# A change to a kernel

A Trainium2 kernel in Tile. Each change is traced through the code before it is run; then its result is given, and at the end why.

## The kernel

This version passes the check below. Parts that the changes do not touch are left out, as marked.

~~~python
from contextlib import ExitStack
import concourse.bass as bass
import concourse.tile as tile
from concourse import mybir
from concourse.masks import make_identity
from concourse._compat import with_exitstack
F32 = mybir.dt.float32
BF16 = mybir.dt.bfloat16
AF = mybir.ActivationFunctionType
ALU = mybir.AluOpType
AX = mybir.AxisListType
HEADS = 8
DH = 64
EPS = 1e-5
FMAX = 3.4028234663852886e38
RND = 12582912.0
GROUP = 4
CAPS = (192,) * 8 + (128,) * 8
F8 = mybir.dt.float8e4
def order_batches(ctx, tc, sh, mask, x, context):
    nc = tc.nc
    P = 128
    B, J = mask.shape
    S = x.shape[1]
    NJ = 6
    TJ = J // NJ
    const = sh.const
    sel = ctx.enter_context(tc.tile_pool(name="sel", bufs=1))
    ps = ctx.enter_context(tc.tile_pool(name="ps_sel", bufs=1, space=bass.MemoryType.PSUM))
    m8 = sel.tile([B, J], mask.dtype, name="m8")
    nc.sync.dma_start(m8, mask)
    m = sel.tile([B, J], BF16, name="m")
    def numbers(tile, pattern, base, step):
        nc.gpsimd.iota(
            tile, pattern=pattern, base=base, channel_multiplier=step, allow_small_or_imprecise_dtypes=True
        )
    number = sel.tile([B, 1], F32, name="number")
    numbers(number, [[0, 1]], 0, 1)
    across = sel.tile([B, B], F32, name="across")
    numbers(across, [[1, B]], 0, 0)
    number_of = sel.tile([B, P], F32, name="number_of")
    numbers(number_of, [[0, P]], 0, 1)
    spread_no = sel.tile([P, 4, 8], F32, name="spread_no")
    start = sel.tile([P, B], F32, name="start")
    numbers(start, [[-S, B]], 0, 0)
    at = sel.tile([P, 4, 8], F32, name="at_token")
    numbers(at, [[7 * P, 4], [P, 8]], 0, 1)
    def spread(dst, src, first, second):
        by4 = src.rearrange("p (g s) -> p g s", s=4)
        first.tensor_copy(
            dst.rearrange("p g (s two) -> p g s two", two=2), by4.unsqueeze(3).to_broadcast([P, 4, 4, 2])
        )
        first.tensor_copy(dst[96:128, :, 1:2], by4[96:128, :, 1:2])
        first.tensor_copy(dst[64:128, :, 3:4], by4[64:128, :, 2:3])
        second.tensor_copy(dst[32:64, :, 5:6], by4[32:64, :, 3:4])
        second.tensor_copy(dst[64:128, :, 5:6], by4[64:128, :, 3:4])
    sh.place = const.tile([P, 256], BF16, name="place")
    sh.place_f = const.tile([P, 320], BF16, name="place_f")
    spread(spread_no, start, nc.gpsimd, nc.gpsimd)
    nc.gpsimd.tensor_tensor(at, at, spread_no, ALU.add)
    tri = sel.tile([TJ, TJ], BF16, name="tri")
# ... lines 62 to 65 left out
    sh.one = one = const.tile([TJ, TJ], BF16, name="one")
    nc.gpsimd.memset(one, 1.0)
    cap = sel.tile([1, B], F32, name="cap")
    nc.gpsimd.memset(cap[:, :8], CAPS[0] + 0.5)
    nc.gpsimd.memset(cap[:, 8:], CAPS[8] + 0.5)
    kept = sel.tile([B, 1], F32, name="kept_of")
# ... lines 72 to 77 left out
    key = sel.tile([B, 1], F32, name="key")
    nc.vector.scalar_tensor_tensor(key, kept, float(B), number, ALU.mult, ALU.add)
    diag = sel.tile([B, B], F32, name="diag")
    nc.vector.tensor_scalar(diag, sh.ident[:B, :B], key, None, ALU.mult)
    pk = ps.tile([B, B], F32, name="pk")
    nc.tensor.matmul(pk, lhsT=sh.ones[:B, :B], rhs=diag, start=True, stop=True)
    above = sel.tile([B, B], F32, name="above")
    nc.vector.tensor_scalar(above, pk, key, None, ALU.is_gt)
    rank = sel.tile([B, 1], F32, name="rank")
    nc.vector.tensor_reduce(rank, above, AX.X, ALU.add)
    perm = sel.tile([B, B], F32, name="perm")
    nc.vector.tensor_scalar(perm, across, rank, None, ALU.is_equal)
    kept_bc = sel.tile([B, P], F32, name="kept_bc")
    nc.vector.tensor_scalar(kept_bc, sh.ones[:B, :], kept, None, ALU.mult)
    perm16 = sel.tile([B, B], BF16, name="perm16")
    nc.gpsimd.tensor_copy(perm16, perm)
    po = ps.tile([P, 2, B], F32, name="po")
    nc.tensor.matmul(po[:, 0, :], lhsT=kept_bc, rhs=perm, start=True, stop=True)
    nc.tensor.matmul(po[:, 1, :], lhsT=number_of, rhs=perm, start=True, stop=True)
    pm = ps.tile([P, NJ, B], F32, name="pm")
    for n in range(NJ):
        nc.tensor.matmul(pm[:TJ, n, :], lhsT=m[:, n * TJ : (n + 1) * TJ], rhs=perm16, start=True, stop=True)
    mT = sel.tile([TJ, NJ, B], BF16, name="mT")
    nc.scalar.copy(mT, pm[:TJ])
    pc = ps.tile([P, NJ, B], F32, name="pc")
    nc.tensor.matmul(pc[:TJ], lhsT=tri, rhs=mT, start=True, stop=False)
    for k in range(1, NJ):
        nc.tensor.matmul(pc[:TJ, k:, :], lhsT=one, rhs=mT[:, : NJ - k, :], start=False, stop=(k == NJ - 1))
    sh.upto = const.tile([TJ, NJ, B], F32, name="upto")
    nc.scalar.copy(sh.upto, pc[:TJ])
    sh.slots = const.tile([P, 2, B], F32, name="slots")
    nc.vector.tensor_copy(sh.slots, po)
    odd = sel.tile([1, 2, B], F32, name="odd")
    nc.vector.tensor_tensor(odd[:, 0, :], sh.slots[0:1, 0, :], cap, ALU.is_gt)
    nc.vector.tensor_scalar(odd[:, 1, :], sh.slots[0:1, 0, :], 0.5, None, ALU.is_lt)
    odds = sel.tile([1, 1], F32, name="odds")
    nc.vector.tensor_reduce(odds, odd, AX.XY, ALU.add)
    n_odd = const.tile([1, 1], mybir.dt.int32, name="n_odd")
    nc.vector.tensor_copy(n_odd, odds)
    sh.first = const.tile([P, B], F32, name="first")
    nc.scalar.activation(sh.first, sh.slots[:, 1, :], AF.Copy, scale=float(J))
    where = sel.tile([P, 4, 8], F32, name="where")
    spread(where, sh.slots[:, 1, :], nc.vector, nc.gpsimd)
    sh.token = const.tile([P, 4, 8], mybir.dt.int32, name="token")
# ... lines 122 to 129 left out
    sh.n_odd = nc.values_load(n_odd[0:1, 0:1], min_val=0, max_val=2 * B)
# ... lines 131 to 133 left out
def flamingo_gated_kernel(
# ... lines 135 to 143 left out
    w_v: bass.AP,
    w_o: bass.AP,
    b_o: bass.AP,
    w1: bass.AP,
# ... lines 148 to 151 left out
):
    nc = tc.nc
    P = 128
    D = x.shape[2]
    C = context.shape[2]
    FF = w1.shape[0]
    ND, NC, NF = D // P, C // P, FF // P
    sh = Shared()
    sh.FF, sh.D = FF, D
    sh.const = const = ctx.enter_context(tc.tile_pool(name="const", bufs=1))
    sh.w1_dram, sh.w2_dram = w1, w2
    sh.ident = const.tile([P, P], F32, name="ident")
    sh.ident16 = const.tile([P, P], BF16, name="ident16")
    sh.ones = const.tile([P, P], F32, name="ones")
    sh.mhalf = const.tile([P, 2], F32, name="mhalf")
    sh.wk = const.tile([P, NC, D], F32, name="wk_sb")
    sh.wv = const.tile([P, NC, D], F32, name="wv_sb")
    sh.wq = const.tile([P, ND, D], F32, name="wq_sb")
    sh.wo = const.tile([P, ND, D], F32, name="wo_sb")
    sh.w1T = const.tile([P, ND, FF], F8, name="w1T")
    sh.w2T = const.tile([P, NF, D], F8, name="w2T")
    sh.bo = const.tile([P, D], F32, name="bo_bc")
    sh.b1 = const.tile([P, FF], F32, name="b1_bc")
    sh.b2 = const.tile([P, D], F32, name="b2_bc")
    sh.tgates = const.tile([P, 2], F32, name="tgates")
    gates = const.tile([P, 2], F32, name="gates")
    nc.gpsimd.memset(sh.ones, 1.0)
    make_identity(nc, sh.ident)
    with ExitStack() as stage:
        order_batches(stage, tc, sh, mask, x, context)
    nc.vector.tensor_copy(sh.ident16, sh.ident)
    nc.gpsimd.memset(sh.mhalf, -0.5)
    nc.sync.dma_start(sh.wq, w_q.rearrange("(c p) i -> p c i", p=P))
    nc.sync.dma_start(sh.wk, w_k.rearrange("(c p) i -> p c i", p=P))
    nc.sync.dma_start(sh.wv, w_v.rearrange("(c p) i -> p c i", p=P))
    nc.sync.dma_start(gates[:, 0:1], g_xattn.partition_broadcast(P))
    nc.sync.dma_start(gates[:, 1:2], g_ffn.partition_broadcast(P))
    nc.scalar.activation(sh.tgates, gates, AF.Tanh)
    def late_loads():
        nc.sync.dma_start(sh.bo, b_o.partition_broadcast(P))
        nc.sync.dma_start(sh.b2, b2.partition_broadcast(P))
        nc.sync.dma_start(sh.wo, w_o.rearrange("(c p) i -> p c i", p=P))
        nc.sync.dma_start(sh.b1, b1.partition_broadcast(P))
    with tc.If(sh.n_odd == 0) as few:
        with ExitStack() as stage:
            compact_path(stage, tc, sh, x, context, out, late_loads)
    with few.Else():
        with ExitStack() as stage:
            late_loads()
            dense_path(stage, tc, sh, x, context, mask, out)
def ternary_weights(tc, sh, gen, evict):
    nc = tc.nc
    P = 128
    FF, D = sh.FF, sh.D
    w1, w2, w1T, w2T, ones, ident16, const = sh.w1_dram, sh.w2_dram, sh.w1T, sh.w2T, sh.ones, sh.ident16, sh.const
    inv_sw = []
    with tc.tile_pool(name="prep", bufs=2) as prep:
        NPC = 4
        W = FF * D // P // NPC
        for wi, wsrc in enumerate((w1, w2)):
            raws = []
            sums = const.tile([P, NPC], F32, name=f"wsums_{wi}")
            for k in range(NPC):
                raw = prep.tile([P, W], F32, tag="raw", name=f"raw_{wi}_{k}", bufs=6)
                rows = wsrc.shape[0] // NPC
                nc.sync.dma_start(
                    raw.rearrange("p (a d) -> p a d", d=wsrc.shape[1]),
                    wsrc[k * rows : (k + 1) * rows, :].rearrange("(a p) d -> p a d", p=P),
                )
                nc.vector.tensor_reduce(
                    sums[:, k : k + 1], raw, AX.X, ALU.add, apply_absolute_value=True
                )
                raws.append(raw)
            tot = const.tile([P, 1], F32, name=f"wtot_{wi}")
            nc.vector.tensor_reduce(tot, sums, AX.X, ALU.add)
            pt = gen([P, 1], F32, f"wtotp_{wi}")
            nc.tensor.matmul(pt, lhsT=ones, rhs=tot, start=True, stop=True)
            mean = const.tile([P, 1], F32, name=f"wmean_{wi}")
            nc.vector.tensor_scalar(mean, pt, 1.0 / (FF * D), 1e-5, ALU.mult, ALU.max)
            sw = const.tile([P, 1], F32, name=f"sw_{wi}")
            nc.vector.reciprocal(sw, mean)
            isw = const.tile([P, 1], F32, name=f"isw_{wi}")
            nc.vector.reciprocal(isw, sw)
            inv_sw.append(isw)
            for k in range(NPC):
                raw = raws[k]
                nc.vector.tensor_scalar(raw, raw, sw, -1.0, ALU.mult, ALU.max)
                nc.vector.tensor_scalar(raw, raw, 1.0, RND, ALU.min, ALU.add)
                wq16 = prep.tile([P, W], BF16, tag="wq16", name=f"wq16_{wi}_{k}")
                nc.scalar.activation(wq16, raw, AF.Copy, bias=-RND)
                if wi == 0:
                    for half in range(2):
                        pt = gen([P, 2, 4, P], BF16, f"w1p_{k}_{half}")
                        for dd in range(2):
                            for a in range(4):
                                at = a * D + (2 * half + dd) * P
                                nc.tensor.transpose(pt[:, dd, a, :], wq16[:, at : at + P], ident16)
                        evict(
                            w1T[:, 2 * half : 2 * half + 2, k * 4 * P : (k + 1) * 4 * P],
                            pt.rearrange("p d a f -> p d (a f)"),
                        )
                else:
                    for half in range(2):
                        pt = gen([P, 8, P], BF16, f"w2p_{k}_{half}")
                        for f in range(8):
                            at = (8 * half + f) * P
                            nc.tensor.transpose(pt[:, f, :], wq16[:, at : at + P], ident16)
                        evict(w2T[:, 8 * half : 8 * half + 8, k * P : (k + 1) * P], pt)
    return inv_sw
def dense_path(ctx, tc, sh, x, context, mask, out):
    nc = tc.nc
    P = 128
    B, S, D = x.shape
    _, J, C = context.shape
    FF = sh.FF
    NQ = 2
    TQ = S // NQ
    NJ = 6
    TJ = J // NJ
    JH = J // 2
    ND = D // P
    NC = C // P
    NF = FF // P
    NP = HEADS // 2
    NB = 512
    ident, ident16, mhalf = sh.ident, sh.ident16, sh.mhalf
    wk_sb, wv_sb, wq_sb, wo_sb, w1T, w2T = sh.wk, sh.wv, sh.wq, sh.wo, sh.w1T, sh.w2T
    bo_bc, b1_bc, b2_bc, tgates = sh.bo, sh.b1, sh.b2, sh.tgates
    bo_bc, b1_bc, b2_bc, tgates = bo_bc[:TQ], b1_bc[:TQ], b2_bc[:TQ], tgates[:TQ]
    pa = ctx.enter_context(tc.tile_pool(name="pa", bufs=1))
    ps_sim = ctx.enter_context(tc.tile_pool(name="ps_sim", bufs=2, space=bass.MemoryType.PSUM))
    ps_gen = ctx.enter_context(tc.tile_pool(name="ps_gen", bufs=3, space=bass.MemoryType.PSUM))
    ps_av = ctx.enter_context(tc.tile_pool(name="ps_av", bufs=1, space=bass.MemoryType.PSUM))
    turn = [0]
    def evict(dst, src):
        turn[0] += 1
        kind = {"saturate": False} if dst.dtype == F8 else {}
        if turn[0] % 2:
            nc.vector.tensor_copy(dst, src, **kind)
        else:
            nc.scalar.copy(dst, src, **kind)
    def gen(shape, dtype, name):
        return ps_gen.tile(shape, dtype, tag="gen", name=name)
    def load_context(b):
        ctx_sb = pa.tile([TJ, NJ, C], F32, tag="ctx", name=f"ctx_{b}")
        nc.sync.dma_start(ctx_sb, context[b].rearrange("(n p) c -> p n c", p=TJ))
        return ctx_sb
    ctx0 = load_context(0)
    live = {}
    def steps_context(b, ctx_sb=None):
        st = live.setdefault(b, {})
        def load():
            st["ctx"] = ctx_sb if ctx_sb is not None else load_context(b)
            st["ctxT"] = pa.tile([P, NC, J], F32, tag="ctxT", name=f"ctxT_{b}")
            st["kT"] = pa.tile([P, NP, J], F32, tag="kv", name=f"kT_{b}", bufs=3)
        def trans(c, h):
            pt = gen([P, JH], F32, f"ctxp_{b}_{c}_{h}")
            for n in range(3):
                nc.tensor.transpose(
                    pt[:, n * TJ : (n + 1) * TJ],
                    st["ctx"][:, 3 * h + n, c * P : (c + 1) * P],
                    ident[:TJ, :TJ],
                )
            evict(st["ctxT"][:, c, h * JH : (h + 1) * JH], pt)
        def keys(p, h):
            pk = gen([P, JH], F32, f"kp_{b}_{p}_{h}")
            for c in range(NC):
                nc.tensor.matmul(
                    pk,
                    lhsT=wk_sb[:, c, p * P : (p + 1) * P],
                    rhs=st["ctxT"][:, c, h * JH : (h + 1) * JH],
                    start=(c == 0),
                    stop=(c == NC - 1),
                )
            evict(st["kT"][:, p, h * JH : (h + 1) * JH], pk)
        steps = [load]
        steps += [lambda c=c, h=h: trans(c, h) for h in range(2) for c in range(NC)]
        steps += [lambda p=p, h=h: keys(p, h) for p in range(NP) for h in range(2)]
        return steps
    def values(b):
        st = live[b]
        v_sb = pa.tile([TJ, NJ, D], F32, tag="kv", name=f"v_{b}", bufs=3)
        for n in range(NJ):
            pv = gen([TJ, D], F32, f"vp_{b}_{n}")
            for c in range(NC):
                nc.tensor.matmul(
                    pv,
                    lhsT=st["ctxT"][:, c, n * TJ : (n + 1) * TJ],
                    rhs=wv_sb[:, c, :],
                    start=(c == 0),
                    stop=(c == NC - 1),
                )
            evict(v_sb[:, n, :], pv)
        st["v"] = v_sb
    for step in steps_context(0, ctx0):
        step()
    values(0)
    inv_sw = ternary_weights(tc, sh, gen, evict)
    pb = ctx.enter_context(tc.tile_pool(name="pb", bufs=1))
    def small(name, n=1):
        return pb.tile([TQ, n], F32, tag=f"s{n}", name=name, bufs=24 if n == 1 else 4)
    def rsqrt_into(dst, src, scale):
        nc.gpsimd.tensor_scalar(dst, src, scale, EPS, ALU.mult, ALU.add)
        nc.gpsimd.tensor_tensor(dst, dst, mhalf[:TQ, 0:1], ALU.pow)
    def layernorm(dst, src, name):
        stats = small(f"bs_{name}", 6)
        nc.vector.bn_stats(stats, src)
        mv = small(f"mv_{name}", 2)
        nc.vector.bn_aggr(mv, stats)
        rstd = small(f"rs_{name}")
        rsqrt_into(rstd, mv[:, 1:2], 1.0)
        nc.vector.tensor_scalar(dst, src, mv[:, 0:1], rstd, ALU.subtract, ALU.mult)
    def row(name):
        return pb.tile([TQ, D], F32, tag="row", name=name, bufs=4)
    def steps_query(b):
        st = live.setdefault(b, {})
        def load():
            st["y"] = []
            for q in range(NQ):
                y = pb.tile([TQ, D], F32, tag="y", name=f"y_{b}_{q}", bufs=2 * GROUP + 2)
                nc.sync.dma_start(y, x[b, q * TQ : (q + 1) * TQ, :])
                st["y"].append(y)
            mb = pb.tile([TQ, J], F32, tag="mask", name=f"mask_{b}", bufs=2)
            nc.gpsimd.dma_start(mb, mask[b].partition_broadcast(TQ))
            nc.gpsimd.tensor_scalar(mb, mb, -1.0, FMAX, ALU.add, ALU.mult)
            st["mask"] = mb
            st["qT"] = pb.tile([P, NP, S], F32, tag="qT", name=f"qT_{b}", bufs=2)
            st["xn"] = []
        def norm(q):
            xn = row(f"xn_{b}_{q}")
            layernorm(xn, st["y"][q], f"x_{b}_{q}")
            st["xn"].append(xn)
        def trans(q):
            if q == 0:
                st["xnT"] = pb.tile([P, ND, S], F32, tag="xnT", name=f"xnT_{b}", bufs=1)
            pt = gen([P, ND, TQ], F32, f"xnp_{b}_{q}")
            for d in range(ND):
                nc.tensor.transpose(
                    pt[:, d, :], st["xn"][q][:, d * P : (d + 1) * P], ident[:TQ, :TQ]
                )
            evict(st["xnT"][:, :, q * TQ : (q + 1) * TQ], pt)
        def query(p):
            pq = gen([P, S], F32, f"qp_{b}_{p}")
            for d in range(ND):
                nc.tensor.matmul(
                    pq,
                    lhsT=wq_sb[:, d, p * P : (p + 1) * P],
                    rhs=st["xnT"][:, d, :],
                    start=(d == 0),
                    stop=(d == ND - 1),
                )
            nc.scalar.mul(st["qT"][:, p, :], pq, DH**-0.5)
        steps = [load]
        steps += [lambda q=q: norm(q) for q in range(NQ)]
        steps += [lambda q=q: trans(q) for q in range(NQ)]
        steps += [lambda p=p: query(p) for p in range(NP)]
        return steps
    def scores(b, q, p):
        st = live[b]
        sims = [
            ps_sim.tile([TQ, 2, NB], F32, tag="sim", name=f"sim_{b}_{q}_{p}_{j}") for j in range(2)
        ]
        for h in range(2):
            for j in range(2):
                nc.tensor.matmul(
                    sims[j][:, h, :JH],
                    lhsT=st["qT"][j * DH : (j + 1) * DH, p, q * TQ : (q + 1) * TQ],
                    rhs=st["kT"][j * DH : (j + 1) * DH, p, h * JH : (h + 1) * JH],
                    start=True,
                    stop=True,
                )
        if p == 0:
            st["sum", q] = pb.tile([TQ, HEADS], F32, tag="sum", name=f"sum_{b}_{q}", bufs=3)
        probs = []
        for j in range(2):
            pr = pb.tile([TQ, J], F32, tag="p", name=f"p_{b}_{q}_{p}_{j}", bufs=4)
            nmax = small(f"nm_{b}_{q}_{p}_{j}")
            nc.vector.tensor_tensor_reduce(
                out=pr.rearrange("t (h k) -> t h k", h=2),
                in0=sims[j][:, :, :JH],
                in1=st["mask"].rearrange("t (h k) -> t h k", h=2),
                scale=-1.0,
                scalar=FMAX,
                op0=ALU.add,
                op1=ALU.min,
                accum_out=nmax,
            )
            h = 2 * p + j
            nc.scalar.activation(
                pr, pr, AF.Exp, bias=nmax, scale=-1.0, accum_out=st["sum", q][:, h : h + 1]
            )
            probs.append(pr)
        return probs
    def weighted(b, q, p, probs):
        st = live[b]
        pT = []
        for g in range(3):
# ... lines 449 to 454 left out
            t = pb.tile([TJ, 4, TQ], F32, tag="pT", name=f"pT_{b}_{q}_{p}_{g}", bufs=4)
            evict(t, pt)
            pT.append(t)
        if p == 0:
            st["av", q] = ps_av.tile([TQ, D], F32, tag="av", name=f"av_{b}_{q}")
# ... lines 460 to 470 left out
        if p == NP - 1:
            rec = pb.tile([TQ, HEADS], F32, tag="sum", name=f"rec_{b}_{q}", bufs=3)
# ... lines 473 to 481 left out
    def project(b, q):
        st = live[b]
# ... lines 484 to 488 left out
        xoT = pb.tile([P, ND, TQ], F32, tag="pT", name=f"xoT_{b}_{q}", bufs=4)
# ... lines 490 to 499 left out
    def quant_scales(src, ss, junk, n, isw, name):
        nc.scalar.activation(junk, src, AF.Square, accum_out=ss)
        amax = small(f"am_{name}")
        nc.vector.tensor_reduce(amax, src, AX.X, ALU.max, apply_absolute_value=True)
        r = small(f"r_{name}")
        rsqrt_into(r, ss, 1.0 / n)
# ... lines 506 to 514 left out
    def ffn_norm(b, q):
        nm = f"{b}_{q}"
        f = {}
        xn = row(f"fx_{nm}")
        layernorm(xn, live[b]["y"][q], f"f_{nm}")
        xq = pb.tile([TQ, D], BF16, tag="xq", name=f"xq_{nm}", bufs=2)
        r, sa, f["c1"] = quant_scales(xn, small(f"ss1_{nm}"), xq, D, inv_sw[0], f"1_{nm}")
        nc.vector.tensor_scalar(xn, xn, r, sa, ALU.mult, ALU.mult)
        nc.vector.tensor_scalar(xq, xn, RND, -RND, ALU.add, ALU.add)
        f["xq"] = xq
        return f
    def ffn_up(b, q, f):
# ... lines 527 to 530 left out
        xqT = pb.tile([P, ND, TQ], BF16, tag="xqT", name=f"xqT_{nm}", bufs=2)
        evict(xqT, pt)
        h = pa.tile([TQ, FF], F32, tag="kv", name=f"h_{nm}", bufs=3)
        for g in range(FF // (2 * NB)):
            ph = ps_sim.tile([TQ, 2, NB], F32, tag="sim", name=f"hp_{nm}_{g}")
            for i in range(2):
                at = (2 * g + i) * NB
                for d in range(ND):
# ... lines 539 to 544 left out
                    )
            cols = slice(2 * g * NB, 2 * (g + 1) * NB)
            nc.vector.scalar_tensor_tensor(
                h[:, cols], ph.rearrange("t i n -> t (i n)"), f["c1"], b1_bc[:, cols], ALU.mult, ALU.add
            )
        nc.scalar.activation(h, h, AF.Gelu)
        hq = pb.tile([TQ, FF], BF16, tag="hq", name=f"hq_{nm}", bufs=2)
# ... lines 552 to 556 left out
    def ffn_down(b, q, f):
        nm = f"{b}_{q}"
        hqT = pb.tile([P, NF, TQ], BF16, tag="hqT", name=f"hqT_{nm}", bufs=1)
        for g in range(NF // 8):
            pt = gen([P, 8, TQ], BF16, f"hqp_{nm}_{g}")
            for i in range(8):
                at = (8 * g + i) * P
                nc.tensor.transpose(pt[:, i, :], f["hq"][:, at : at + P], ident16[:TQ, :TQ])
            evict(hqT[:, 8 * g : 8 * g + 8, :], pt)
        po = gen([TQ, D], F32, f"fp_{nm}")
        for k in range(NF):
# ... lines 568 to 572 left out
        nc.vector.scalar_tensor_tensor(o, o, tgates[:, 1:2], live[b]["y"][q], ALU.mult, ALU.add)
        nc.sync.dma_start(out[b, q * TQ : (q + 1) * TQ, :], o)
    for step in steps_query(0):
        step()
    NU = NQ * NP
    for g0 in range(0, B, GROUP):
        batches = range(g0, g0 + GROUP)
        units = [(b, q, p) for b in batches for q in range(NQ) for p in range(NP)]
        probs = scores(*units[0])
        todo = []
        late = []
        for i, (b, q, p) in enumerate(units):
            if q == 0 and p == 0:
                if "v" not in live[b]:
                    values(b)
                todo = steps_context(b + 1) + steps_query(b + 1) if b + 1 < B else []
            u = q * NP + p
            n = -(-len(todo) // (NU - u))
            for step in todo[:n]:
                step()
            todo = todo[n:]
            after = scores(*units[i + 1]) if i + 1 < len(units) else None
            while late:
                project(*late.pop())
            weighted(b, q, p, probs)
            if p == NP - 1:
                late.append((b, q))
            probs = after
        while late:
            project(*late.pop())
        tiles = [(b, q) for b in batches for q in range(NQ)]
# ... lines 604 to 613 left out
def compact_path(ctx, tc, sh, x, context, out, late_loads):
    nc = tc.nc
    P = 128
    B, S, D = x.shape
    _, J, C = context.shape
    FF = sh.FF
    NQ = 2
    TQ = S // NQ
    NJ = 6
    TJ = J // NJ
    ND = D // P
    NC = C // P
    NF = FF // P
    NP = HEADS // 2
    NB = 512
    NTOK = B * S // P
    RING = 4 * S
# ... lines 631 to 634 left out
    pa = ctx.enter_context(tc.tile_pool(name="pa", bufs=1))
    ps_sim = ctx.enter_context(tc.tile_pool(name="ps_sim", bufs=2, space=bass.MemoryType.PSUM))
    ps_gen = ctx.enter_context(tc.tile_pool(name="ps_gen", bufs=4, space=bass.MemoryType.PSUM))
    load = {"v": 0.0, "s": 0.0}
    def evict(dst, src, cols):
        kind = {"saturate": False} if dst.dtype == F8 else {}
        v, s = 80 + 1.2 * cols, 90 + 1.0 * cols
        if load["v"] + v <= load["s"] + s:
            load["v"] += v
            nc.vector.tensor_copy(dst, src, **kind)
        else:
            load["s"] += s
            nc.scalar.copy(dst, src, **kind)
    def gen(shape, dtype, name):
        return ps_gen.tile(shape, dtype, tag="gen", name=name)
    def wide(shape, dtype, name):
        return ps_sim.tile(shape, dtype, tag="sim", name=name)
    def numbers(tile, pattern, base, step):
        nc.gpsimd.iota(
            tile, pattern=pattern, base=base, channel_multiplier=step, allow_small_or_imprecise_dtypes=True
        )
    def pow_half(dst):
        nc.gpsimd.tensor_tensor(dst, dst, sh.mhalf[:, : dst.shape[1]], ALU.pow)
    def small(name, n=2):
        return pa.tile([P, n], F32, tag=f"s{n}", name=name, bufs=24 if n == 2 else 6)
    def token(t):
        return sh.token[:, t // 7, t % 7 : t % 7 + 1]
    x_rows = x.rearrange("b s d -> (b s) d")
    out_rows = out.rearrange("b s d -> (b s) d")
    def fetch_x(dst, t):
        nc.gpsimd.indirect_dma_start(
            out=dst,
            out_offset=None,
            in_=x_rows,
            in_offset=bass.IndirectOffsetOnAxis(ap=token(t), axis=0),
            bounds_check=B * S - 1,
            oob_is_err=False,
        )
    live = [{} for _ in range(B + 1)]
    kctx = context.rearrange("b j c -> (b j) c")
    def select(s):
        st = live[s]
        nt = 2 if CAPS[s] > P else 1
        ind = pa.tile([TJ, NJ, 256], BF16, tag="ind", name=f"ind_{s}", bufs=1)
        for n in range(NJ):
# ... lines 680 to 693 left out
        keys = pa.tile([P, 2], I32, tag="keys", name=f"keys_{s}", bufs=3)
        nc.vector.tensor_scalar(
            keys[:, :nt], pi[:, :nt], float(J - 1), sh.first[:, s : s + 1], ALU.min, ALU.add
        )
        st["keys"] = keys
        mb = pa.tile([TQ, 320], F32, tag="mask", name=f"mask_{s}", bufs=1)
        nm = 320 if nt > 1 else P
        nc.vector.tensor_scalar(
            mb[:, :nm], sh.place_f[:TQ, :nm], sh.slots[:TQ, 0, s : s + 1], -FMAX, ALU.is_ge, ALU.mult
        )
        st["mask"] = mb
    def gather(s):
        st = live[s]
        nt = 2 if CAPS[s] > P else 1
        kept = pa.tile([P, 2, C], F32, tag="ctx", name=f"ctx_{s}", bufs=2)
        for t in range(nt):
            nc.gpsimd.indirect_dma_start(
                out=kept[:, t, :],
                out_offset=None,
                in_=kctx,
                in_offset=bass.IndirectOffsetOnAxis(ap=st["keys"][:, t : t + 1], axis=0),
                bounds_check=B * J - 1,
                oob_is_err=False,
            )
        st["ctx"] = kept
    v_rest = []
    for i in range(2):
        t = pa.tile([P, NP, 2, DH], F32, name=f"v_rest_{i}")
        nc.vector.memset(t, 0.0)
        v_rest.append(t)
    def context_pieces(s):
        st = live[s]
        cap = CAPS[s]
        nt = 2 if cap > P else 1
        def trans(c0, c1):
            if c0 == 0:
                st["ctxT"] = pa.tile([P, NC, 256], F32, tag="ctxT", name=f"ctxT_{s}", bufs=1)
                st["kT"] = pa.tile([P, NP, 320], F32, tag="kT", name=f"kT_{s}", bufs=2)
                st["v"] = pa.tile([P, D], F32, tag="v", name=f"v_{s}", bufs=2)
            pt = gen([P, c1 - c0, nt * P], F32, f"ctxp_{s}_{c0}")
            for c in range(c0, c1):
                for t in range(nt):
                    nc.tensor.transpose(
                        pt[:, c - c0, t * P : (t + 1) * P], st["ctx"][:, t, c * P : (c + 1) * P], ident
                    )
            evict(st["ctxT"][:, c0:c1, : nt * P], pt, (c1 - c0) * nt * P)
        def keys(p0):
            pk = gen([P, 2, cap], F32, f"kp_{s}_{p0}")
            for p in (p0, p0 + 1):
                for c in range(NC):
                    nc.tensor.matmul(
                        pk[:, p - p0, :],
                        lhsT=sh.wk[:, c, p * P : (p + 1) * P],
                        rhs=st["ctxT"][:, c, :cap],
                        start=(c == 0),
                        stop=(c == NC - 1),
                    )
            evict(st["kT"][:, p0 : p0 + 2, :cap], pk, 2 * cap)
            if cap > P:
                evict(st["kT"][DH:, p0 : p0 + 2, 192:], pk[DH:, :, :P], 2 * P)
        def values(t):
            pv = gen([P, D], F32, f"vp_{s}_{t}")
            for c in range(NC):
                nc.tensor.matmul(
                    pv,
                    lhsT=st["ctxT"][:, c, t * P : (t + 1) * P],
                    rhs=sh.wv[:, c, :],
                    start=(c == 0),
                    stop=(c == NC - 1),
                )
            if t == 0:
                evict(st["v"], pv, D)
            else:
                st["v_rest"] = v_rest[s % 2]
                by = pv.rearrange("p (i j d) -> p i j d", j=2, d=DH)
                for j in range(2):
                    rows = slice(j * DH, (j + 1) * DH)
                    evict(st["v_rest"][rows, :, j, :], by[rows, :, j, :], D // 2)
        pieces = [(0.5 * nt, lambda: trans(0, 2)), (0.3 * nt, lambda: trans(2, 3))]
        pieces += [(0.01 * cap, lambda p=p: keys(p)) for p in (0, 2)]
        pieces += [(2.6, lambda t=t: values(t)) for t in range(nt)]
        return pieces
    normed = {}
    def fetch(i):
        xp = pa.tile([P, 2, D], F32, tag="x", name=f"x_{i}", bufs=3)
        for k in range(2):
            fetch_x(xp[:, k, :], 2 * i + k)
        normed[i] = xp
    def norm(i, ks=(0, 1)):
        xp = normed[i]
        name = f"x{i}_{ks[0]}"
        part = slice(ks[0], ks[-1] + 1)
        mv = small(f"mv_{name}", 4).rearrange("p (k n) -> p k n", k=2)
        for k in ks:
# ... lines 788 to 800 left out
    def norm_first(k):
        xp = normed[0]
        st = small(f"bs_x0_{k}", 6)
        nc.vector.bn_stats(st, xp[:, k, :])
        mv = small(f"mv_x0_{k}", 4)
        nc.vector.bn_aggr(mv[:, :2], st)
        rstd = small(f"rs_x0_{k}")
        nc.vector.tensor_scalar(rstd[:, :1], mv[:, 1:2], EPS, None, ALU.add)
        power = nc.gpsimd.tensor_tensor(rstd[:, :1], rstd[:, :1], sh.mhalf[:, :1], ALU.pow)
        nc.vector.tensor_scalar(xp[:, k, :], xp[:, k, :], mv[:, 0:1], rstd[:, :1], ALU.subtract, ALU.mult)
        return power.ins
    def slot_xnT(s):
        if "xnT" not in live[s]:
            live[s]["xnT"] = pa.tile([P, ND, S], F32, tag="xnT", name=f"xnT_{s}", bufs=2)
        return live[s]["xnT"]
    def turn(t):
# ... lines 817 to 820 left out
        while a < (t + 1) * P:
            s = a // S
            b = min((t + 1) * P, (s + 1) * S)
            evict(
                slot_xnT(s)[:, :, a - s * S : b - s * S],
                pt[:, :, a - t * P : b - t * P],
# ... lines 827 to 829 left out
    def query_pieces(s):
        st = live[s]
        def query(p):
            if p == 0:
                st["qT"] = pa.tile([P, NP, S], F32, tag="qT", name=f"qT_{s}", bufs=2)
            pq = gen([P, 2, S], F32, f"qp_{s}_{p}")
            for i in range(2):
                for d in range(ND):
# ... lines 838 to 843 left out
                    )
            evict(st["qT"][:, p : p + 2, :], pq, 2 * S)
        pieces = [(0.4, lambda t=t: turn(t)) for t in tiles_of(s)]
        pieces += [(3.0, lambda p=p: query(p)) for p in (0, 2)]
        return pieces
    def tiles_of(s):
        return range(-(-s * S // P), -(-(s + 1) * S // P))
    def norm_pieces(s):
        pieces = []
        for t in tiles_of(s):
            if t % 2 == 0:
                pieces.append((0.0, lambda t=t: norm(t // 2)))
                if t // 2 + 2 < NTOK // 2:
                    pieces.append((0.0, lambda t=t: fetch(t // 2 + 2)))
        return pieces
    UNITS = [(q, u) for u in range(2) for q in range(NQ)]
    def scores(s, n):
        st = live[s]
        cap = CAPS[s]
        q, u = UNITS[n]
        sim = wide([TQ, 2, 2, 256], F32, f"sim_{s}_{n}")
        begin = P if cap > P else 0
        for i in range(2):
            p = 2 * u + i
            for j in range(2):
                nc.tensor.matmul(
                    sim[:, j, i, :cap],
                    lhsT=st["qT"][j * DH : (j + 1) * DH, p, q * TQ : (q + 1) * TQ],
                    rhs=st["kT"][j * DH : (j + 1) * DH, p, j * begin : j * begin + cap],
                    start=True,
                    stop=True,
                )
        probs = pa.tile([TQ, 4, 192], F32, tag="p", name=f"p_{s}_{n}", bufs=3)
        total = small(f"sum_{s}_{n}", 4)
        for i in range(2):
            for j in range(2):
                h = 2 * i + j
                nmax = pa.tile([TQ, 1], F32, tag="nm", name=f"nm_{s}_{n}_{h}", bufs=12)
                nc.vector.tensor_tensor_reduce(
                    out=probs[:, h, :cap],
                    in0=sim[:, j, i, :cap],
                    in1=st["mask"][:, j * begin : j * begin + cap],
                    scale=-(DH**-0.5),
                    scalar=FMAX,
                    op0=ALU.add,
                    op1=ALU.min,
                    accum_out=nmax,
                )
                nc.scalar.activation(
                    probs[:, h, :cap],
                    probs[:, h, :cap],
                    AF.Exp,
                    bias=nmax,
                    scale=-1.0,
                    accum_out=total[:TQ, h : h + 1],
                )
        rec = small(f"rec_{s}_{n}", 4)
        nc.vector.reciprocal(rec[:TQ], total[:TQ])
        nc.gpsimd.tensor_tensor(
            probs[:, :, :cap],
            probs[:, :, :cap],
            rec[:TQ].unsqueeze(2).to_broadcast([TQ, 4, cap]),
            ALU.mult,
        )
        load["v"] += 4 * (150 + 1.05 * cap + 83) + 150
        load["s"] += 4 * (250 + 0.96 * cap + 187)
        st["p", n] = probs
    def turn_probs(s, n):
        st = live[s]
        q, u = UNITS[n]
        cols = slice(q * TQ, (q + 1) * TQ)
        probs = st.pop(("p", n))
        if n == 0:
            st["pT"] = pa.tile([P, 12, S], F32, tag="pT", name=f"pT_{s}", bufs=1)
        pt = gen([P, 4, TQ], F32, f"ptp_{s}_{n}")
        for h in range(4):
            c = CAPS[s] - P if h % 2 else 0
            nc.tensor.transpose(pt[:, h, :], probs[:, h, c : c + P], ident[:TQ, :TQ])
        evict(st["pT"][:, 4 * u : 4 * u + 4, cols], pt, 4 * TQ)
        if CAPS[s] > P:
            pt = gen([P, 2, TQ], F32, f"ptr_{s}_{n}")
            for i in range(2):
                c = 2 * i * 192 + P
                nc.tensor.transpose(
                    pt[:, i, :], probs.rearrange("t h k -> t (h k)")[:, c : c + P], ident[:TQ, :TQ]
                )
            evict(st["pT"][:, 8 + 2 * u : 10 + 2 * u, cols], pt, 2 * TQ)
    xoT = pa.tile([P, NP, RING], F32, name="xoT")
    def weighted(s):
        st = live[s]
        rest = CAPS[s] > P
        av = wide([P, 2, NB], F32, f"av_{s}")
        by = av[:, :, : 2 * S].rearrange("p a (i q) -> p a i q", i=2)
        for a in range(2):
            for i in range(2):
                p = 2 * a + i
                for j in range(2):
                    nc.tensor.matmul(
                        by[j * DH : (j + 1) * DH, a, i, :],
                        lhsT=st["v"][:, (2 * p + j) * DH : (2 * p + j + 1) * DH],
                        rhs=st["pT"][:, 2 * p + j, :],
                        start=(i == 0),
                        stop=(not rest and i == 1),
                    )
        if rest:
            for a in range(2):
                for i in range(2):
                    p = 2 * a + i
                    nc.tensor.matmul(
                        by[:, a, i, :],
                        lhsT=st["v_rest"][:, p].rearrange("p j d -> p (j d)"),
                        rhs=st["pT"][:, 8 + p, :],
                        start=False,
                        stop=(i == 1),
                    )
        at = (s % 4) * S
        for a in range(2):
            evict(xoT[:, 2 * a : 2 * a + 2, at : at + S], by[:, a], 2 * S)
    def attention_pieces(s):
        a = 4.0 if CAPS[s] > P else 2.6
        t = 0.8 if CAPS[s] > P else 0.5
        c = 1.4 if CAPS[s] > P else 1.0
        def both(n):
            scores(s, n)
            scores(s, n + 1)
        def wait():
            pass
        pieces = [(3.0, wait)]
        pieces += [(t, lambda n=n: turn_probs(s, n)) for n in (0, 1)]
        pieces += [(c, lambda: both(2)), (3.0, wait)]
# ... lines 974 to 978 left out
    def residual(i):
        f = pairs[i] = {}
        f["y"] = y = late["rows"].tile([P, 2, D], F32, tag="y", name=f"y_{i}", bufs=3)
        for k in range(2):
            fetch_x(y[:, k, :], 2 * i + k)
        for k in range(2):
            nc.gpsimd.tensor_tensor(y[:, k, :], y[:, k, :], sh.bo, ALU.add)
    def project(i, k):
        y = pairs[i]["y"]
        at = (2 * i + k) * P % RING
        po = gen([P, D], F32, f"op_{i}_{k}")
        for d in range(ND):
            nc.tensor.matmul(
                po, lhsT=xoT[:, d, at : at + P], rhs=sh.wo[:, d, :], start=(d == 0), stop=(d == ND - 1)
            )
        nc.vector.scalar_tensor_tensor(y[:, k, :], po, sh.tgates[:, 0:1], y[:, k, :], ALU.mult, ALU.add)
        load["v"] += 700
    def quantiser(amax, part, least, name):
        k = small(f"k_{name}")
        nc.vector.tensor_scalar(k[:, part], amax[:, part], least, 1.0 / 127.0, ALU.max, ALU.mult)
        nc.vector.reciprocal(k[:, part], k[:, part])
        load["v"] += 300
        return k
    def unquantiser(amax, r, part, isw, name):
        c = small(f"c_{name}")
        nc.gpsimd.tensor_tensor(c[:, part], amax[:, part], r[:, part], ALU.mult)
        nc.gpsimd.tensor_scalar(c[:, part], c[:, part], 1e-5, None, ALU.max)
        nc.gpsimd.tensor_scalar(c[:, part], c[:, part], isw, None, ALU.mult)
        return c
    def normalise(i, ks=(0, 1)):
        f = pairs[i]
        y = f["y"]
        name = f"{i}_{ks[0]}"
        part = slice(ks[0], ks[-1] + 1)
        mv = small(f"mv_y{name}", 4).rearrange("p (k n) -> p k n", k=2)
        if ks[0] == 0:
            f["fx"] = late["rows"].tile([P, 2, D], F32, tag="hq", name=f"fx_{i}", bufs=3)
            f["xq"] = pa.tile([P, 2, D], BF16, tag="xq", name=f"xq_{i}", bufs=3)
            f["xqT"] = pa.tile([P, 2 * ND, P], BF16, tag="xq", name=f"xqT_{i}", bufs=3)
# ... lines 1018 to 1023 left out
        amax = small(f"a1_{name}")
        nc.vector.tensor_reduce(amax[:, part], fx[:, part, :], AX.X, ALU.max, apply_absolute_value=True)
        scale = quantiser(amax, part, 1e-5 * EPS, f"1_{name}")
        for k in ks:
            nc.vector.tensor_scalar(xq.bitcast(I16)[:, k, :], fx[:, k, :], scale[:, k : k + 1], None, ALU.mult)
        nc.vector.tensor_copy(xq[:, part, :], xq.bitcast(I16)[:, part, :])
        nc.sync.dma_start_transpose(
            out=xqT[:, ks[0] * ND : (ks[-1] + 1) * ND, :], in_=xq[:, part, :].rearrange("p n d -> p (n d)")
        )
# ... lines 1033 to 1040 left out
    def up(i, k, g):
        f = pairs[i]
        if g == 0:
            f["h", k] = pa.tile([P, FF], F32, tag="h", name=f"h_{i}_{k}", bufs=2)
        h = f["h", k]
        ph = wide([P, 2, NB], F32, f"hp_{i}_{k}_{g}")
        for n in range(2):
            at = (2 * g + n) * NB
            for d in range(ND):
# ... lines 1050 to 1055 left out
                )
        cols = slice(2 * g * NB, 2 * (g + 1) * NB)
        nc.vector.scalar_tensor_tensor(
            h[:, cols], ph.rearrange("t i n -> t (i n)"), f["c1", k], sh.b1[:, cols], ALU.mult, ALU.add
        )
        load["v"] += 1280
    def gelu(i, ks=(0, 1)):
        f = pairs[i]
        name = f"{i}_{ks[0]}"
        part = slice(ks[0], ks[-1] + 1)
        ss = small(f"ss_{name}")
        amax = small(f"a2_{name}")
        for k in ks:
            nc.scalar.activation(f["h", k], f["h", k], AF.Gelu)
        for k in ks:
            h = f["h", k]
            nc.vector.tensor_reduce(amax[:, k : k + 1], h, AX.X, ALU.max, apply_absolute_value=True)
            scale = quantiser(amax, slice(k, k + 1), 1e-5 * EPS**0.5, f"2_{i}_{k}")
            hq = late["rows"].tile([P, FF], BF16, tag="hq", name=f"hq_{i}_{k}", bufs=3)
            nc.vector.tensor_scalar(hq.bitcast(I16), h, scale[:, k : k + 1], None, ALU.mult)
            nc.vector.tensor_copy(hq, hq.bitcast(I16))
            f["hqT", k] = hqT = late["rows"].tile([P, NF, P], BF16, tag="hqT", name=f"hqT_{i}_{k}", bufs=2)
            nc.sync.dma_start_transpose(out=hqT, in_=hq)
        for k in ks:
            sq = late["rows"].tile([P, FF], BF16, tag="hq", name=f"sq_{i}_{k}", bufs=3)
# ... lines 1081 to 1089 left out
    def down(i, k):
# ... lines 1091 to 1099 left out
        nc.gpsimd.indirect_dma_start(
# ... lines 1101 to 1104 left out
            bounds_check=B * S - 1,
            oob_is_err=False,
        )
    NPAIR = NTOK // 2
    def up_pieces(i):
        p = [(1.8, lambda k=k, g=g: up(i, k, g)) for k in range(2) for g in range(2)]
        return p + [(0.0, lambda: gelu(i))]
    def down_pieces(i):
        return [(3.5, lambda k=k: down(i, k)) for k in range(2)]
    def project_pieces(i):
        p = [(3.5, lambda k=k: project(i, k)) for k in range(2)]
        return p + [(0.0, lambda: normalise(i))]
    W = 1024
    NPC = FF * D // P // W
    sh.isw = [None, None]
    raws = {}
    weight_sums = []
    def load_weights(wi, c):
        raws[wi, c] = raw = late["raw"].tile([P, W], F32, tag="raw", name=f"raw_{wi}_{c}", bufs=NPC)
        if wi == 0 and c == 0:
            nc.scalar.copy(raw[0:1, 0:1], live[0]["ctx"][0:1, 0, 0:1])
        if wi == 0:
            return nc.sync.dma_start(
                raw.rearrange("p (a d) -> p a d", d=D),
                sh.w1_dram[c * 2 * P : (c + 1) * 2 * P, :].rearrange("(a p) d -> p a d", p=P),
            ).ins
        at = c % 2 * W
        return nc.sync.dma_start(raw, sh.w2_dram[c // 2 * P : (c // 2 + 1) * P, at : at + W]).ins
    def sum_weights(wi, c):
        if c == 0:
            weight_sums.append(pa.tile([P, NPC], F32, name=f"wsums_{wi}"))
        if c == 1:
            late["junk"] = pa.tile([P, FF], F32, tag="h", name=f"junk_{wi}", bufs=2)
        raw = raws[wi, c]
        if c % 2 == 0:
            nc.vector.tensor_reduce(
                weight_sums[wi][:, c : c + 1], raw, AX.X, ALU.add, apply_absolute_value=True
            )
        else:
            nc.scalar.activation(late["junk"][:, :W], raw, AF.Abs, accum_out=weight_sums[wi][:, c : c + 1])
    weight_scale = [None, None]
    def scale_weights(wi):
        tot = small(f"wtot_{wi}")
        nc.vector.tensor_reduce(tot[:, 0:1], weight_sums[wi], AX.X, ALU.add)
        pt = gen([P, 1], F32, f"wtotp_{wi}")
        nc.tensor.matmul(pt, lhsT=sh.ones, rhs=tot[:, 0:1], start=True, stop=True)
        mean = small(f"wmean_{wi}")
        nc.vector.tensor_scalar(mean[:, 0:1], pt, 1.0 / (FF * D), 1e-5, ALU.mult, ALU.max)
        sw = pa.tile([P, 1], F32, name=f"sw_{wi}")
        nc.vector.reciprocal(sw, mean[:, 0:1])
        isw = pa.tile([P, 1], F32, name=f"isw_{wi}")
        nc.vector.reciprocal(isw, sw)
        if wi == 0:
            nc.vector.tensor_scalar(isw, isw, 1.0 / 127.0, None, ALU.mult)
        else:
            nc.vector.tensor_scalar(isw, isw, sh.tgates[:, 1:2], 1.0 / 127.0, ALU.mult, ALU.mult)
        weight_scale[wi] = sw
        sh.isw[wi] = isw
    quantised = {}
    def round_weights(wi, c):
        raw = raws.pop((wi, c))
        quantised[wi, c] = w16 = pa.tile([P, W], BF16, tag="xq", name=f"w16_{wi}_{c}", bufs=3)
        nc.vector.tensor_scalar(raw, raw, weight_scale[wi], 1.0, ALU.mult, ALU.min)
        nc.vector.tensor_scalar(w16.bitcast(I16), raw, -1.0, None, ALU.max)
        nc.vector.tensor_copy(w16, w16.bitcast(I16))
        load["v"] += 1700
    def turn_weights(wi, c):
        w16 = quantised.pop((wi, c))
        pt = gen([P, 8, P], BF16, f"wp_{wi}_{c}")
        if wi == 0:
            for d in range(ND):
                for a in range(2):
                    at = a * D + d * P
                    nc.tensor.transpose(pt[:, 2 * d + a, :], w16[:, at : at + P], ident16)
            evict(w1T[:, :, c * 2 * P : (c + 1) * 2 * P], pt.rearrange("p (d a) f -> p d (a f)", d=ND), 8 * P)
        else:
            for f in range(8):
                nc.tensor.transpose(pt[:, f, :], w16[:, f * P : (f + 1) * P], ident16)
            f = c % 2 * 8
            evict(w2T[:, f : f + 8, c // 2 * P : (c // 2 + 1) * P], pt, 8 * P)
    def weight_pieces(wi):
        p = []
# ... lines 1187 to 1198 left out
    def merge(*streams):
# ... lines 1200 to 1202 left out
        pos = [0] * len(streams)
        while True:
            left = [n for n in range(len(streams)) if pos[n] < len(streams[n])]
            if not left:
# ... lines 1207 to 1212 left out
    def weave(a, b):
        outl = []
        ia = ib = 0
        while ia < len(a) or ib < len(b):
            if ib >= len(b) or (ia < len(a) and ia * len(b) <= ib * len(a)):
                outl.append(a[ia])
                ia += 1
            else:
                outl.append(b[ib])
                ib += 1
        return outl
# ... lines 1224 to 1232 left out
    late["stage"] = ExitStack()
    late["raw"] = late["stage"].enter_context(tc.tile_pool(name="raw", bufs=1))
    with tc.issue_after(load_weights(0, 0)):
        for c in range(1, NPC):
            load_weights(0, c)
    for piece in query_pieces(0) + context_pieces(0):
        piece[1]()
    for _, piece in norm_pieces(1):
        piece()
    select(2)
    for c in range(NPC):
        sum_weights(0, c)
    scale_weights(0)
    for dst in (sh.wo[0:1, 0, 0:1], sh.bo[0:1, 0:1], sh.b1[0:1, 0:1], sh.b2[0:1, 0:1]):
        nc.scalar.copy(dst, weight_sums[0][0:1, NPC - 1 : NPC])
    late_loads()
    scores(0, 0)
    scores(0, 1)
    begun = 0
    for s in range(B):
        other = norm_pieces(s + 2) if s + 2 < B else []
        if s + 2 < B:
            other.append((0.0, lambda s=s: gather(s + 2)))
        if s + 3 < B:
            other.append((0.0, lambda s=s: select(s + 3)))
        if s + 1 < B:
            other += weave(context_pieces(s + 1), query_pieces(s + 1))
        flow = []
        if s < 2:
            flow = weight_pieces(s)
        elif 256 * (begun + 1) <= S * s:
# ... lines 1264 to 1267 left out
            begun += 1
            flow.append((0.0, lambda i=i: residual(i)))
            flow += project_pieces(i)
            if i >= 2:
# ... lines 1272 to 1275 left out
        if s == 1:
            late["stage"].close()
            late["rows"] = ctx.enter_context(tc.tile_pool(name="rows", bufs=1))
# ... lines 1279 to 1281 left out
    while begun < NPAIR + 2:
# ... lines 1283 to 1285 left out
        if i < NPAIR:
            a.append((0.0, lambda i=i: residual(i)))
            a += project_pieces(i)
        b = down_pieces(i - 2) if i - 2 < NPAIR else []
        c = up_pieces(i - 1) if i - 1 < NPAIR else []
        for _, piece in a + weave(c, b):
            piece()
_INS = [
# ... lines 1294 to 1297 left out
_OUTS = [((16, 224, 512), "float32")]
def kernel(**inputs):
# ... lines 1300 to 1303 left out
    from concourse.bass_utils import run_bass_kernel_spmd as _run
    nc = _bacc.Bacc("TRN2", target_bir_lowering=False, num_devices=1)
    arrays, args = {}, []
    for name in _INS:
        a = _np.ascontiguousarray(inputs[name])
        arrays[f"in_{name}_dram"] = a
        args.append(nc.dram_tensor(f"in_{name}_dram", a.shape, _mybir.dt.from_np(a.dtype), kind="ExternalInput").ap())
    for i, (shape, dtype) in enumerate(_OUTS):
        dt = _mybir.dt.from_np(_np.dtype(dtype))
        args.append(nc.dram_tensor(f"out_{i}_dram", shape, dt, kind="ExternalOutput").ap())
# ... lines 1314 to 1319 left out
~~~

## The check

Each version is built for the chip and then run in the instruction-level simulator with its race detector on. The run must end, and the outputs must be finite and agree with the reference within bounds. A version can fail by a data race, a semaphore race, a deadlock, NaN or inf, wrong values, a read of memory that it has not written, or a refusal by the build. The simulator fills memory that was never written with NaN and refuses most reads of bytes that still belong to an earlier tile. Tile gives a tile its slot at its first write; tiles of one tag take their slots in the order in which the code first writes them, while other ready work may be reordered; a deadlock over slots is found when the kernel is built. The race detector takes semaphore waits and drains, with what follows from them, as order. Queue order serves between TensorE's matmuls and transposes, except in the row-tile case below; on another engine it does not order a compute instruction's write after an earlier compute instruction's read, whatever the distance. It also counts as data races, when nothing orders them, two engines on one PSUM bank and 32-partition quadrant, reads included; two matmuls from different row tiles of one tiling mode into one bank and quadrant; and two Pool instructions in which different Q7 cores both read or both write the same 16 partitions, the cores being counted from each operand's start partition. A wait on an engine's compute instruction covers its earlier compute instructions. Most reads of SBUF or PSUM bytes last written under another tensor's name are refused, padding included.

## Change 1, to the kernel above

~~~diff
--- before.py
+++ after.py
@@ -187,17 +187,24 @@
     nc.sync.dma_start(gates[:, 0:1], g_xattn.partition_broadcast(P))
     nc.sync.dma_start(gates[:, 1:2], g_ffn.partition_broadcast(P))
     nc.scalar.activation(sh.tgates, gates, AF.Tanh)
-    def late_loads():
+    def late_loads(crossed):
         nc.sync.dma_start(sh.bo, b_o.partition_broadcast(P))
         nc.sync.dma_start(sh.b2, b2.partition_broadcast(P))
-        nc.sync.dma_start(sh.wo, w_o.rearrange("(c p) i -> p c i", p=P))
+        by = w_o.rearrange("(c p) i -> p c i", p=P)
+        if crossed:
+            h = P // 2
+            nc.sync.dma_start(sh.wo[:, 0::2, :], by[:, 0::2, :])
+            nc.sync.dma_start(sh.wo[:h, 1::2, :], by[h:, 1::2, :])
+            nc.sync.dma_start(sh.wo[h:, 1::2, :], by[:h, 1::2, :])
+        else:
+            nc.sync.dma_start(sh.wo, by)
         nc.sync.dma_start(sh.b1, b1.partition_broadcast(P))
     with tc.If(sh.n_odd == 0) as few:
         with ExitStack() as stage:
             compact_path(stage, tc, sh, x, context, out, late_loads)
     with few.Else():
         with ExitStack() as stage:
-            late_loads()
+            late_loads(False)
             dense_path(stage, tc, sh, x, context, mask, out)
 def ternary_weights(tc, sh, gen, evict):
     nc = tc.nc
@@ -716,11 +723,6 @@
                 oob_is_err=False,
             )
         st["ctx"] = kept
-    v_rest = []
-    for i in range(2):
-        t = pa.tile([P, NP, 2, DH], F32, name=f"v_rest_{i}")
-        nc.vector.memset(t, 0.0)
-        v_rest.append(t)
     def context_pieces(s):
         st = live[s]
         cap = CAPS[s]
@@ -764,11 +766,11 @@
             if t == 0:
                 evict(st["v"], pv, D)
             else:
-                st["v_rest"] = v_rest[s % 2]
+                st["v_rest"] = pa.tile([P, NP, DH], F32, tag="v_rest", name=f"v_rest_{s}", bufs=2)
                 by = pv.rearrange("p (i j d) -> p i j d", j=2, d=DH)
                 for j in range(2):
                     rows = slice(j * DH, (j + 1) * DH)
-                    evict(st["v_rest"][rows, :, j, :], by[rows, :, j, :], D // 2)
+                    evict(st["v_rest"][rows], by[rows, :, j, :], D // 2)
         pieces = [(0.5 * nt, lambda: trans(0, 2)), (0.3 * nt, lambda: trans(2, 3))]
         pieces += [(0.01 * cap, lambda p=p: keys(p)) for p in (0, 2)]
         pieces += [(2.6, lambda t=t: values(t)) for t in range(nt)]
@@ -938,8 +940,9 @@
             for i in range(2):
                 p = 2 * a + i
                 for j in range(2):
+                    rows = slice((i ^ j) * DH, ((i ^ j) + 1) * DH)
                     nc.tensor.matmul(
-                        by[j * DH : (j + 1) * DH, a, i, :],
+                        by[rows, a, i, :],
                         lhsT=st["v"][:, (2 * p + j) * DH : (2 * p + j + 1) * DH],
                         rhs=st["pT"][:, 2 * p + j, :],
                         start=(i == 0),
@@ -949,13 +952,16 @@
             for a in range(2):
                 for i in range(2):
                     p = 2 * a + i
-                    nc.tensor.matmul(
-                        by[:, a, i, :],
-                        lhsT=st["v_rest"][:, p].rearrange("p j d -> p (j d)"),
-                        rhs=st["pT"][:, 8 + p, :],
-                        start=False,
-                        stop=(i == 1),
-                    )
+                    for j in range(2):
+                        keys = slice(j * DH, (j + 1) * DH)
+                        rows = slice((i ^ j) * DH, ((i ^ j) + 1) * DH)
+                        nc.tensor.matmul(
+                            by[rows, a, i, :],
+                            lhsT=st["v_rest"][keys, p, :],
+                            rhs=st["pT"][keys, 8 + p, :],
+                            start=False,
+                            stop=(i == 1),
+                        )
         at = (s % 4) * S
         for a in range(2):
             evict(xoT[:, 2 * a : 2 * a + 2, at : at + S], by[:, a], 2 * S)
@@ -1245,7 +1251,7 @@
     scale_weights(0)
     for dst in (sh.wo[0:1, 0, 0:1], sh.bo[0:1, 0:1], sh.b1[0:1, 0:1], sh.b2[0:1, 0:1]):
         nc.scalar.copy(dst, weight_sums[0][0:1, NPC - 1 : NPC])
-    late_loads()
+    late_loads(True)
     scores(0, 0)
     scores(0, 1)
     begun = 0
~~~

### Trace

1. The diff, hunk by hunk.
- Hunk 1: `late_loads(crossed)`. When crossed, `sh.wo` is loaded by three DMAs: even chunks unchanged, odd chunks with partition halves 0–63 and 64–127 exchanged. The dense branch passes `False`.
- Hunk 2: removes the two zeroed tiles `v_rest_0`, `v_rest_1` ([P, NP, 2, DH]) and their VectorE memsets.
- Hunk 3: `v_rest` becomes a tagged tile [P, NP, DH], tag `v_rest`, bufs=2, written by two evicts on rows 0–63 and 64–127.
- Hunk 4: the main matmuls of `weighted` write PSUM rows `(i ^ j) * DH` of `av` instead of `j * DH`.
- Hunk 5: the rest matmul (K=128, M=128) is split into two matmuls with K=64, M=64. Operands are on partitions `keys`, outputs on `rows`.
- Hunk 6: `compact_path` calls `late_loads(True)`.

2. Constants. `_OUTS` gives B=16, S=224, D=512, so ND=4, NP=4, TQ=112, DH=64. `av = wide([P, 2, NB], F32)` has NB=512, so `av[:, a]` is 2 KiB per partition, one bank per `a`. `by[:, a, i, :]` covers columns i·224 to i·224+223 of bank `a`. Slots s=0..7 have cap 192, so `rest` is true for them. Which branch runs depends on `sh.n_odd`, which comes from mask data that is not printed. Hunks 2–6 concern the compact branch.

3. Hunk 1, the DMAs. Do they cover `sh.wo` exactly once? `0::2` gives chunks 0 and 2 on all 128 partitions. `1::2` gives chunks 1 and 3, one DMA per partition half. The three regions are disjoint and together complete. The SBUF side takes partitions from dim 0 only. Each run is 512 fp32 contiguous, with no cast, so SP is a legal queue. The earlier write `nc.scalar.copy(dst, ...)` to `sh.wo[0:1, 0, 0:1]` overlaps only the first DMA, and Tile tracks that as write after write. The two other DMAs lose the delay that copy gave, which affects timing only. The `False` path is the old single DMA.

4. Hunks 2 and 3, who writes the new `v_rest`? `values(1)` writes `st["v_rest"][0:64]` from `by[0:64, :, 0, :]` and `[64:128]` from `by[64:128, :, 1, :]`, each of shape [64, 4, 64]. All 128 × 4 × 64 elements are written under the name `v_rest_{s}` before `weighted(s)` reads them. The two evicts read PSUM quadrants 0–1 and 2–3 of `pv`, which are disjoint, as before. The removed memsets carried only the waits of the first evicts on them. Space falls from 2 × 2 KiB to 2 × 1 KiB per partition.

5. Can the `v_rest` slots deadlock? `v_rest_{s+1}` is written from `context_pieces(s + 1)` during iteration s. It takes the slot of `v_rest_{s-1}`, last read by `weighted(s-1)`. For s=1, `v_rest_2` reuses the slot of `v_rest_0`. For s=6, `v_rest_7` reuses that of `v_rest_5`. The old `v_rest[s % 2]` needed the same order for correct values: a write for s+1 traced before `weighted(s-1)` would have corrupted it. The place of `weighted` in `attention_pieces` is left out. The printed lines show no cycle.

6. Hunk 4, accumulation flags in bank a. The trips are:
- (i=0, j=0): rows 0–63, columns 0–223, start=True.
- (0,1): rows 64–127, start=True.
- (1,0): rows 64–127, columns 224–447, start=False.
- (1,1): rows 0–63, columns 224–447, start=False.

The Trainium skill, "PSUM — Partial Sum Buffer", states that a first matmul clears the bits of the whole bank on the quadrants it writes. The i=1 matmuls therefore find clear bits on both halves and overwrite. All four have K=128 from partition 0, one row tile, so queue order serves between them.

7. Does the crossing match `sh.wo`? For odd p (i=1), head 2p+0 lands on rows 64–127 and head 2p+1 on rows 0–63, and the evict carries this to `xoT[:, p]`. `project` contracts `xoT[:, d]` with `sh.wo[:, d, :]`. For d=1 and 3, `sh.wo[:h]` holds `by[h:]`, the weight rows of head 2p+1, and `sh.wo[h:]` holds those of head 2p. Odd d equals odd p, since p = 2a+i. The pairing is consistent, and the loop of hunk 4 crosses for cap 128 slots too.

8. Hunk 5, values. The old lhsT was block diagonal: keys 0–63 fed head j=0 and keys 64–127 fed head j=1. The new matmul j contracts `v_rest[keys, p]` (head 2p+j) with `pT[keys, 8+p]` and adds into the rows where step 6 placed head 2p+j. The bits there are set by the main matmuls, so start=False accumulates. The arithmetic is unchanged. Both operands start on the same partition, 0 or 64, and outputs start at 0 or 64, which are legal tile positions.

9. Hunk 5, row tiles and banks. With K=64 and M=64 each matmul is a 64×64 tile whose row tile is set by `keys`. For a=0, all in bank 0:
- (0,0): row tile 0, quadrants 0–1, columns 0–223.
- (0,1): row tile 64, quadrants 2–3, columns 0–223.
- (1,0): row tile 0, `i ^ j` = 1, quadrants 2–3, columns 224–447.
- (1,1): row tile 64, `i ^ j` = 0, quadrants 0–1, columns 224–447.

Do two different row tiles write the same bank and quadrant? (0,1) and (1,0) are neighbours on TensorE. They use row tiles 64 and 0 in one tiling mode, and both write quadrants 2–3 of bank 0. (0,0) and (1,1) do the same on quadrants 0–1. With rows `j * DH` each quadrant would have had one row tile only; the `i ^ j` crossing is what mixes them. The pattern repeats for a=1 in bank 1, and for every s from 0 to 7.

10. Is there an order between (0,1) and (1,0)? Their columns are disjoint, so no data dependency joins them, and the code adds no wait or drain. Their inputs `pT[:, 8]` and `pT[:, 9]` wait on evicts by VectorE or ScalarE that follow `turn_probs` transposes, earlier than all of `weighted`. Such a wait says nothing about matmul (0,1) having completed. Tile gives two TensorE instructions queue order only, and both writes are into the one tile `av`. The check states that queue order does not serve across row tiles. The same skill page states that writes from different row tiles of one tiling mode into one bank and quadrant collide, and that disjoint columns do not help. The pair is unordered. In `scores`, by contrast, `sim[:, j]` puts each row tile j in its own bank (2 × 256 fp32 = 2 KiB).

11. Between hunks 4 and 5: the main matmuls are K=128, a different tiling mode from the 64×64 ones, writing the same elements. Whether that pair is also counted does not change the class, and step 10 is enough.

12. Weighing. Space shrinks, operands are legal, no slot cycle appears, every read has a writer and the values agree. The one fault is the pair of rest matmuls from row tiles 64 and 0 into one bank and quadrant of `av`. It is present on every schedule at `weighted(0)`, provided the compact branch is the one taken, which the unprinted inputs decide. The forecast is a data race of the PSUM bank kind.

Verdict before the run: it fails with a data race (chance of passing: 10 in 100).

### Result

The version failed with a data race.

~~~text
PsumBankConflict: PSUM bank conflict (core 0): PE WRITE(av_0_853) and the earlier PE WRITE(av_0_853) both use PSUM bank 0, partitions 64-95, and nothing orders them: the earlier instruction is PE instruction #363 and engine PE is only synchronized with PE instructions through #328. PSUM collision: two Tensor Engine matmuls from different row tiles (stationary operands at SBUF partitions 64 and 0, tiling mode 64x64) write the same PSUM bank quadrant (partitions 64-127 and 64-127) without ordering. The PE array runs different row tiles of one tiling mode concurrently; on trn2 this is NRT error 1004 (PSUM_COLLISION) at 4 or more fp32 columns per matmul and silently wrong sums at 1-2 columns.
Prior Instruction I-863 :  PE Matmult out=[dt.float32@av_0_853_set+65536:[[1024, 64], [1, 224]]] in=[dt.float32@pT_0_652_set+173824:[[2688, 64], [1, 224]], dt.float32@v_rest_0_407_set+16384:[[256, 64], [1, 64]]] start_tensor_calc=False stop_tensor_calc=False tile_size=(64, 64) tile_position=(64, 64) 
Current Instruction I-864 :  PE Matmult out=[dt.float32@av_0_853_set+65760:[[1024, 64], [1, 224]]] in=[dt.float32@pT_0_652_set+2016:[[2688, 64], [1, 224]], dt.float32@v_rest_0_407_set+64:[[256, 64], [1, 64]]] start_tensor_calc=False stop_tensor_calc=True tile_size=(64, 64) tile_position=(0, 64) 
~~~

## Trying a fix

Step 9 of the trace found this. Instruction I-863 is the rest matmul (i=0, j=1), row tile 64, columns from 0. I-864 is (i=1, j=0), row tile 0, columns from 224. Both write partitions 64-127 of bank 0 of `av_0_853`. A bank per `i` keeps the crossing and separates them.

~~~diff
--- before.py
+++ after.py
@@ -936,5 +936,5 @@
         rest = CAPS[s] > P
         av = wide([P, 2, NB], F32, f"av_{s}")
-        by = av[:, :, : 2 * S].rearrange("p a (i q) -> p a i q", i=2)
+        by = av[:, :, : 2 * S].rearrange("p i (a q) -> p a i q", a=2)
         for a in range(2):
             for i in range(2):
@@ -946,6 +946,6 @@
                         lhsT=st["v"][:, (2 * p + j) * DH : (2 * p + j + 1) * DH],
                         rhs=st["pT"][:, 2 * p + j, :],
-                        start=(i == 0),
-                        stop=(not rest and i == 1),
+                        start=(a == 0),
+                        stop=(not rest and a == 1),
                     )
         if rest:
@@ -961,9 +961,9 @@
                             rhs=st["pT"][keys, 8 + p, :],
                             start=False,
-                            stop=(i == 1),
+                            stop=(a == 1),
                         )
         at = (s % 4) * S
-        for a in range(2):
-            evict(xoT[:, 2 * a : 2 * a + 2, at : at + S], by[:, a], 2 * S)
+        for i in range(2):
+            evict(xoT[:, i::2, at : at + S], by[:, :, i], 2 * S)
     def attention_pieces(s):
         a = 4.0 if CAPS[s] > P else 2.6
~~~

Bank `i` now holds both values of `a`. Within it, row tile 0 reaches only one partition half and row tile 64 only the other. The first main matmuls with a=0 clear both halves of each bank, so a=1 overwrites and the rest adds. Evicts write chunks `i::2`, which matches p = 2a+i. PSUM space stays at two banks. The new risks are the permuted view, the strided evict and a later fault that the first hid. Chance of passing: 88 in 100.

The patched version passed the check.

The run confirms that a bank per `i`, with the matching flags and evicts, removes the conflict; on a chip the patched version was not run. It cures the fault, adds no wait and keeps the whole change. The forecast's "row tile 0 reaches only one partition half" holds for the rest matmuls alone: the K=128 main ones start at partition 0 and write both halves. Given up is an overlap: bank 0 is now written until a=1, so its evict cannot start after a=0. `scores` needs no mending.

## Why change 1 failed

The rule is in the message and in the Trainium skill, "PSUM — Partial Sum Buffer": different row tiles of one tiling mode writing one bank and quadrant raise error 1004 from 4 fp32 columns. These write 224, so a chip would be harmed too. Before the change one K=128 matmul per `a` and `i` gave a single row tile. The vendor guide quoted on that page is stricter, barring different row tiles from one bank at once; the repair still has two per bank, in different quadrants.

The trace in hindsight. Step 9 decided it, and step 10 showed the pair unordered. Step 4 is false in "carried only the waits of the first evicts": the old rest matmul read the zero blocks of `v_rest`, so it depended on the memsets too. Step 5 rested on left-out lines of `attention_pieces`; the build found no slot cycle. The result settles that the compact branch ran. Step 11's pair of tiling modes also stands in the patched version, which passed, so the checker does not count it there.

To carry over. When matmuls take operands that start on different partitions, as when a K=128 matmul is split into halves, list tiling mode, row tile, PSUM bank and output quadrants for each piece, and check that no bank and quadrant is written from two row tiles of one tiling mode without a wait or an explicit drain, even at disjoint columns.
